# A change to a kernel

A Trainium2 kernel in raw Bass. Each change is traced through the code before it is run; then its result is given, and at the end why.

## The inputs

The reference program's inputs, by name, type and shape:

~~~text
x: float32 [128, 32, 128]
ctx_1024: float32 [128, 257, 128]
fside_BxS2_0: float32 [128, 257]
itok_BxS2_0_99: int32 [128, 257]
mask_1x1xSxS2_fk1: float32 [1, 1, 32, 257]
L0_xattn_Wq: float32 [128, 128]
L0_xattn_bq: float32 [128]
L0_xattn_Wk: float32 [128, 128]
L0_xattn_bk: float32 [128]
L0_xattn_Wv: float32 [128, 128]
L0_xattn_bv: float32 [128]
L0_xattn_Wo: float32 [128, 128]
L0_xattn_bo: float32 [128]
L0_attn_time_decay: float32 [128]
L0_attn_time_first: float32 [128]
L0_attn_key_w: float32 [128, 128]
L0_attn_value_w: float32 [128, 128]
L0_attn_recep_w: float32 [128, 128]
L0_attn_out_w: float32 [128, 128]
L0_ffn_gate_w: float32 [128, 24]
L0_ffn_gate_b: float32 [24]
L0_ffn_w1: float32 [24, 128, 512]
L0_ffn_b1: float32 [24, 512]
L0_ffn_w2: float32 [24, 512, 128]
L0_ffn_b2: float32 [24, 128]
L1_xattn_wq_w: float32 [128, 128]
L1_xattn_wq_b: float32 [128]
L1_xattn_wk_w: float32 [128, 128]
L1_xattn_wk_b: float32 [128]
L1_xattn_wv_w: float32 [128, 128]
L1_xattn_wv_b: float32 [128]
L1_xattn_dense_w: float32 [128, 128]
L1_xattn_dense_b: float32 [128]
L1_attn_Wq: float32 [128, 512]
L1_attn_Wkv: float32 [128, 1024]
L1_attn_Wo: float32 [512, 128]
L1_attn_bo: float32 [128]
L1_attn_rel_emb: float32 [32, 8]
L1_ffn_W_exp: float32 [128, 512]
L1_ffn_b_exp: float32 [512]
L1_ffn_up_weights: float32 [9, 256, 2, 2]
L1_ffn_up_bias: float32 [512]
L1_ffn_down_weights: float32 [9, 256, 2, 2]
L1_ffn_W_con: float32 [512, 128]
L1_ffn_b_con: float32 [128]
L1_ffn_down_bias: float32 [128]
L2_xattn_wq: float32 [128, 128]
L2_xattn_bq: float32 [128]
L2_xattn_wk: float32 [128, 128]
L2_xattn_bk: float32 [128]
L2_xattn_wv: float32 [128, 128]
L2_xattn_bv: float32 [128]
L2_xattn_wo: float32 [128, 128]
L2_xattn_bo: float32 [128]
L2_attn_segment_pos: int32 [8, 512]
L2_attn_a_param: float32 [128]
L2_attn_ig_w: float32 [8, 16, 16]
L2_attn_ig_b: float32 [8, 16]
L2_attn_ag_w: float32 [8, 16, 16]
L2_attn_ag_b: float32 [8, 16]
L2_ffn_Wr: float32 [128, 8]
L2_ffn_W1: float32 [8, 128, 512]
L2_ffn_b1: float32 [8, 512]
L2_ffn_W2: float32 [8, 512, 128]
L2_ffn_b2: float32 [8, 128]
L2_ffn_fw1: float32 [128, 512]
L2_ffn_fb1: float32 [512]
L2_ffn_fw2: float32 [512, 128]
L2_ffn_fb2: float32 [128]
L3_xattn_Wq: float32 [128, 128]
L3_xattn_Wk: float32 [128, 128]
L3_xattn_Wv: float32 [128, 128]
L3_xattn_Wo: float32 [128, 128]
L3_xattn_bo: float32 [128]
L3_attn_in_proj_w: float32 [384, 128]
L3_attn_in_proj_b: float32 [384]
L3_attn_out_proj_w: float32 [128, 128]
L3_attn_out_proj_b: float32 [128]
L3_ffn_gate_w: float32 [8, 128]
L3_ffn_expert_w1: float32 [8, 128, 256]
L3_ffn_expert_w2: float32 [8, 256, 128]
L3_ffn_ln_gamma: float32 [128]
L3_ffn_ln_beta: float32 [128]
~~~

## The kernel

This version passes the check below. Parts that the changes do not touch are left out, as marked.

~~~python
from contextlib import ExitStack
import concourse.bass as bass
from concourse import mybir
F32 = mybir.dt.float32
I32 = mybir.dt.int32
ACT = mybir.ActivationFunctionType
ALU = mybir.AluOpType
AX = mybir.AxisListType
P = 128
NB = 128
S = 32
KEYS = 257
TILES = NB * S // P
BPT = P // S
GT = 4
GW = GT * P
GROUPS = TILES // GT
HEADS = 16
EPS = 1e-5
# ... lines 20 to 22 left out
SLOTS = ["x0_q", "x0_k", "x0_v", "x0_o", "a0_v", "a0_r", "a0_o", "x1_q", "x1_k", "x1_v", "x1_o",
         "x2_q", "x2_k", "x2_v", "x2_o", "a2_i", "a2_a", "x3_q", "x3_k", "x3_v", "x3_o",
         "a3_q", "a3_k", "a3_v", "a3_o"] + [f"a1_{n}{c}" for n in "qkvo" for c in range(4)]
WAT = {n: i for i, n in enumerate(SLOTS)}
VECS = ["x0_bq", "x0_bk", "x0_bv", "x1_bq", "x1_bk", "x1_bv", "x2_bq", "x2_bk", "x2_bv",
        "a3_bq", "a3_bk", "a3_bv", "zero", "time_decay", "time_first", "a_param", "ig_b", "ag_b",
        "up_b0", "up_b1", "up_b2", "up_b3"]
VAT = {n: i for i, n in enumerate(VECS)}
ROWS = ["x0_bo", "x1_bo", "a1_bo", "x2_bo", "x3_bo", "a3_bo", "b_con", "down_bias", "gamma", "beta", "zero"]
RAT = {n: i for i, n in enumerate(ROWS)}
CONSTS = {"ident": 128, "group": 4, "head": 4, "later": 32, "rev": 24, "upto": 128,
# ... lines 34 to 37 left out
    CAT[_n] = (_at, _at + _w)
    _at += _w
NCONST = _at
DMA_SIGNALS = ["loaded", "ctx_loaded", "row_loaded", "w_loaded", "w_loaded0", "w_loaded1", "ct_loaded0", "ct_loaded1", "ct_loaded2",
               "ct_loaded3", "stored", "stored0", "stored1", "stored2", "stored3"] + [f"vl_loaded{j}" for j in range(8)] + \
# ... lines 43 to 49 stand in the diff
           "kv_psum", "k_psum", "k_ready", "v_ready", "s_summed", "exp_done", "pT_psum", "a_ready",
           "o_ready", "pl_psum", "pl_ready", "pT2_psum", "pT2_ready",
           "up_psum", "gelu_ready", "down_psum", "copied", "logits", "stage_ready",
           "c_turned", "c_ready", "x_turned", "xT_ready", "u_psum", "u_ready", "uT_psum", "h_ready", "yb_psum", "yb_ready", "scan_ready", "a_done", "b_done", "c_done", "d_done", "e_done", "hot_ready", "hot_used"]
class Signal:
    def __init__(self, sem, base, unit):
        self.sem, self.base, self.unit = sem, base, unit
# ... lines 57 to 69 left out
class Steps:
    def __init__(self, eng, signals, name):
        self.eng, self.signals, self.name = eng, signals, name
        self.base, self.k = signals.total[name], 0
    def link(self, ins):
        self.k += 1
        ins.then_inc(self.signals.sems[self.name], 1)
        self.eng.wait_ge(self.signals.sems[self.name], self.base + self.k)
    def count(self, ins):
        self.k += 1
        ins.then_inc(self.signals.sems[self.name], 1)
    def wait(self):
        self.eng.wait_ge(self.signals.sems[self.name], self.base + self.k)
    def loop(self, start, stop, per):
        return _StepLoop(self, start, stop, per)
    def close(self):
        self.signals.total[self.name] = self.base + self.k
class _StepLoop:
    def __init__(self, steps, start, stop, per):
        self.s, self.start, self.stop, self.per = steps, start, stop, per
# ... lines 90 to 100 left out
def program(nc, T, out):
    with ExitStack() as ctx:
        def sb(name, shape, dt=F32):
            return ctx.enter_context(nc.sbuf_tensor(name, shape, dt))
        sig = Signals(ctx, nc)
        B = [ctx.enter_context(nc.psum_tensor(f"bank{i}", [P, 512], F32)) for i in range(8)]
        X = sb("X", [P, TILES, P])
        XNT = sb("XNT", [P, TILES * P])
# ... lines 109 to 114 left out
        mean = sb("mean", [P, TILES])
        rstd = sb("rstd", [P, TILES])
        names = {}
        def hold(scope, name, shape):
            names[name] = names.get(name, 0) + 1
            return scope.enter_context(nc.sbuf_tensor(f"{name}_{names[name]}", shape, F32))
        def const(name):
            return C[:, CAT[name][0]:CAT[name][1]]
        def w(name):
            return W[:, WAT[name], :]
        def v(name):
            return V[:, VAT[name]:VAT[name] + 1]
        def r(name):
            return R[0:1, RAT[name], :]
        ident = const("ident")
# ... lines 130 to 133 left out
        with nc.Block() as block:
            @block.sync
            def _(sp):
                for dst, src in ((X, xt), (C, T["consts"])):
                    sp.dma_start(dst[:], src).then_inc(loaded.sem, 16)
                for dst, src in ((W, T["weights"]), (V, T["vecs"]), (R, T["rows"]), (GW0, T["gate0"]), (GB, T["gate0_b"]),
                                 (GW2, T["gate2"]), (GW3, T["gate3"])):
                    sp.dma_start(dst[:], src).then_inc(rest_loaded.sem, 16)
                for n, s in sig.sems.items():
                    if sig.credit[n] and n != "loaded":
# ... lines 144 to 232 stand in the diff
            with nc.Block() as block:
                @block.tensor
                def _(pe):
                    with pe.Fori(0, GROUPS // 2) as i:
                        for q in range(2):
                            g = i * 2 + q
                            for j, (dst, wt, src, bias, scale) in enumerate(jobs):
                                pe.wait_ge(*done[j](g - 1))
                                pe.matmul(B[2 * j + q][:], wt, src[:, bass.ds(g * GW, GW)],
                                          start=True, stop=True).then_inc(psum[j].sem, 1)
                @block.vector
                def _(dve):
                    with dve.Fori(0, GROUPS // 2) as i:
                        for q in range(2):
                            g = i * 2 + q
                            for j in (0, 2):
                                if j < len(jobs):
                                    dst, wt, src, bias, scale = jobs[j]
                                    dve.wait_ge(*psum[j](g + 1))
                                    dve.tensor_scalar(dst[:, bass.ds(g * GW, GW)], B[2 * j + q][:], bias, scale,
                                                      ALU.add, ALU.mult).then_inc(done[j].sem, 1)
                if len(jobs) > 1:
                    assert jobs[1][4] == 1.0
                    @block.scalar
                    def _(act):
                        with act.Fori(0, GROUPS // 2) as i:
                            for q in range(2):
                                g = i * 2 + q
                                act.wait_ge(*psum[1](g + 1))
                                act.activation(jobs[1][0][:, bass.ds(g * GW, GW)], B[2 + q][:], ACT.Identity,
                                               bias=jobs[1][3]).then_inc(done[1].sem, 1)
        def attn16(name, src, bv, bo, causal):
            with ExitStack() as c2:
# ... lines 266 to 274 stand in the diff
                e = sb2("e", [P, 2, GW])
                pt = sb2("pt", [P, 2, GW])
                m = sb2("m", [P, 2, 4, P])
                mx, sm = sb2("mx", [P, 2, 16]), sb2("sm", [P, 2, 16])
                q_built, v_turned, v_built = sig("q_built", 32), sig("v_turned", 32), sig("v_built", 32)
# ... lines 280 to 286 left out
                def masked(eng, dst, srcap, mask):
                    return eng.tensor_tensor(dst, srcap.unsqueeze(2).to_broadcast([P, BPT, 4, S]),
                                             mask.unsqueeze(1).unsqueeze(3).to_broadcast([P, BPT, 4, S]), ALU.mult)
                block = c2.enter_context(nc.Block())
                def run(eng, stages, depth):
# ... lines 292 to 343 left out
                def _(act):
                    def stages(t, q, ok):
                        if ok(t):
                            act.wait_ge(*centred(t + 1))
                            act.activation(SB[t % 4][:], SB[t % 4][:], ACT.Exp).then_inc(exp_ready.sem, 1)
                        u, z = t - 1, 1 - q
                        if ok(u):
# ... lines 351 to 354 left out
                            for j in range(4):
                                ins = act.activation(m[:, z, j, :], B[2 + z][:, j * P:(j + 1) * P], ACT.Identity,
                                                     bias=bvh[:, j:j + 1], scale=const("head")[:, j:j + 1])
# ... lines 358 to 360 left out
                def _(dve):
# ... lines 362 to 368 left out
                    def turn(t, q):
                        dve.wait_ge(*v_built(t - 1))
                        dve.transpose(vt[:, q, :], VT[:, bass.ds(t * P, P)]).then_inc(v_turned.sem, 1)
                    def stages(t, q, ok):
                        if ok(t):
# ... lines 374 to 378 left out
                            dve.tensor_tensor(sv, sv, mx[:, q, :].unsqueeze(2).to_broadcast([P, 16, S]),
                                              ALU.subtract).then_inc(centred.sem, 1)
                        u, z = t - 3, 1 - q
                        if ok(u):
                            dve.wait_ge(*y_psum(u + 1))
                            xt_ = X[:, bass.ds(u, 1), :]
                            dve.tensor_tensor(xt_, xt_, B[4 + z][:, 0:P].unsqueeze(1), ALU.add).then_inc(x_added.sem, 1)
                        if ok(t + 1):
                            turn(t + 1, 1 - q)
                        if ok(t):
                            dve.wait_ge(*exp_ready(t + 1))
                            sv = SB[t % 4][:].rearrange("p (g k) -> p g k", k=S)
                            st_.link(dve.tensor_reduce(sm[:, q, :], sv, AX.X, ALU.add))
# ... lines 392 to 397 left out
                    run(dve, stages, 3)
                    st_.close()
        def rwkv():
            with ExitStack() as c2:
# ... lines 402 to 408 stand in the diff
                ex = sb2("ex", [P, 4, S])
                bb = sb2("bb", [P, S + 1])
                den = sb2("den", [P, S])
                decay = sb2("decay", [P, 16, S])
# ... lines 413 to 421 left out
                def _(dve):
                    st_ = Steps(dve, sig, "dve_step")
# ... lines 424 to 430 left out
                    st_.wait()
# ... lines 432 to 448 left out
                    def add(g, q):
                        dve.wait_ge(*y_psum(g + 1))
                        xg = X[:, bass.ds(g * GT, GT), :]
# ... lines 452 to 470 left out
                    st_.close()
                @block.scalar
                def _(act):
                    act.wait_ge(*a_done(1))
                    act.activation(ex[:], ex[:], ACT.Exp).then_inc(b_done.sem, 1)
                    with act.Fori(0, GROUPS) as g:
                        rg = RT[:, bass.ds(g * GW, GW)]
                        act.activation(rg, rg, ACT.Sigmoid).then_inc(exp_ready.sem, 1)
                @block.tensor
                def _(pe):
                    with pe.Fori(0, GROUPS // 2) as i:
                        for q in range(2):
# ... lines 483 to 485 left out
                            for j in range(GT):
                                ins = pe.matmul(B[q][:, j * P:(j + 1) * P],
                                                y[:, q].rearrange("p b s -> p (b s)")[:, j * P:(j + 1) * P],
                                                w("a0_o"), start=True, stop=True)
                            ins.then_inc(y_psum.sem, 1)
        def rglru():
            with ExitStack() as c2:
# ... lines 493 to 499 stand in the diff
                gx = sb2("gx", [P, 2, 16, S])
                a_done, b_done = sig("a_done", 1), sig("b_done", 1)
                exp_ready, d_done, e_done = sig("exp_ready", 8), sig("d_done", 8), sig("e_done", 8)
                copied, y_done = sig("copied", 8), sig("sums_ready", 8)
# ... lines 504 to 507 left out
                def _(act):
                    st_ = Steps(act, sig, "act_step")
                    st_.link(act.activation(cp[:, 0:1], v("a_param"), ACT.Abs))
                    st_.link(act.activation(cp[:, 0:1], cp[:, 0:1], ACT.Exp, scale=-1.0))
                    act.activation(cp[:, 0:1], cp[:, 0:1], ACT.Ln, bias=1.0).then_inc(a_done.sem, 1)
                    st_.close()
                    with act.Fori(0, GROUPS) as g:
                        tok = bass.ds(g * GW, GW)
                        act.activation(GX[:, tok], GX[:, tok], ACT.Sigmoid)
                        act.activation(GA[:, tok], GA[:, tok], ACT.Sigmoid).then_inc(exp_ready.sem, 1)
                    act.wait_ge(*b_done(1))
                    with st_.loop(0, GROUPS // 2, 2) as i:
                        for q in range(2):
                            g = i * 2 + q
                            ga = GA[:, bass.ds(g * GW, GW)].rearrange("p (b s) -> p b s", s=S)
# ... lines 523 to 525 left out
                            act.activation(a2[:, q], ga, ACT.Exp, scale=cp[:, 2:3]).then_inc(d_done.sem, 1)
                            act.activation(ash[:, q], ga, ACT.Exp, scale=cp[:, 1:2]).then_inc(copied.sem, 1)
                            act.wait_ge(*e_done(g + 1))
                            st_.link(act.activation(a2[:, q], a2[:, q], ACT.Ln))
                            act.activation(a2[:, q], a2[:, q], ACT.Exp, scale=0.5).then_inc(y_done.sem, 1)
                    st_.close()
                @block.vector
                def _(dve):
# ... lines 534 to 536 left out
                    st_.wait()
# ... lines 538 to 545 left out
                    with st_.loop(0, GROUPS // 2, 20) as i:
                        for q in range(2):
# ... lines 548 to 569 left out
                            xg = X[:, bass.ds(g * GT, GT), :]
# ... lines 571 to 574 left out
                def _(pe):
                    with pe.Fori(0, GROUPS // 2) as i:
                        for q in range(2):
                            g = i * 2 + q
                            pe.wait_ge(*scan_ready(g + 1))
                            pe.wait_ge(*x_added(g - 1))
                            for j in range(GT):
                                ins = pe.transpose(B[q][:, j * P:(j + 1) * P],
                                                   p[:, q].rearrange(flat)[:, j * P:(j + 1) * P], ident)
                            ins.then_inc(y_psum.sem, 1)
        def gate_logits(G, E, gw, bias_row):
            with ExitStack() as c2:
                logits = sig("logits", 2)
                bias = hold(c2, "bias", [P, E])
# ... lines 589 to 591 left out
                def _(pe):
                    if bias_row is not None:
                        pe.matmul(B[2][:, 0:E], ones_row, bias_row, start=True, stop=True)
                    for h in range(2):
                        for j in range(HT_):
                            t = h * HT_ + j
                            ins = pe.matmul(B[h][:, j * E:(j + 1) * E], XNT[:, t * P:(t + 1) * P], gw, start=True, stop=True)
                        ins.then_inc(logits.sem, 1)
                @block.vector
                def _(dve):
# ... lines 602 to 612 left out
                    st_.wait()
# ... lines 614 to 623 left out
        def route(kind, E, gw, bias_row, chosen):
            with ExitStack() as c2:
# ... lines 626 to 637 left out
                def _(act):
                    act.wait_ge(*a_done(1))
                    if kind == "pairs":
                        act.activation(m2[:], m2[:], ACT.Exp).then_inc(b_done.sem, 1)
                    else:
                        act.activation(G[:], G[:], ACT.Exp).then_inc(b_done.sem, 1)
                if kind == "capacity":
                    @block.tensor
                    def _(pe):
                        for e in range(E):
                            pe.wait_ge(*c_done(e + 1))
                            pe.matmul(B[0][:, 0:TILES], const("upto"), elig[:], start=True, stop=True)
                            pe.matmul(B[1][:, 0:TILES], const("ones"), elig[:], start=True, stop=True)\
                                .then_inc(d_done.sem, 1)
                @block.vector
                def _(dve):
                    st_ = Steps(dve, sig, "dve_step")
                    if kind == "pairs":
# ... lines 656 to 659 left out
                        dve.tensor_tensor(m2[:], m2[:], m1[:], ALU.subtract).then_inc(a_done.sem, 1)
# ... lines 661 to 666 left out
                        st_.wait()
                    else:
                        st_.link(dve.tensor_reduce(m1[:], G[:], AX.X, ALU.max))
                        dve.tensor_tensor(G[:], G[:], bc(m1[:], E), ALU.subtract).then_inc(a_done.sem, 1)
# ... lines 671 to 680 left out
                    if kind == "capacity":
# ... lines 682 to 692 left out
                        for e in range(E):
                            st_.link(dve.tensor_tensor(keep[:], G[:, :, e], fb[:], ALU.mult))
                            dve.tensor_tensor(elig[:], G[:, :, e], keep[:], ALU.subtract).then_inc(c_done.sem, 1)
# ... lines 696 to 716 left out
        def experts(E, FC, Y, Cmb, w1, b1, w2, ready=None):
            with ExitStack() as c2:
# ... lines 719 to 726 left out
                steps = E * GROUPS
# ... lines 728 to 745 left out
                def _(sp):
                    def body(e, h, s, last):
                        sp.wait_ge(*down_psum(8 * (e - 1)))
                        sp.dma_start(W1[:, s, :], w1[bass.ds(e, 1)].rearrange("e p f -> p (e f)")).then_inc(w_loaded[s].sem, 16)
                        sp.dma_start(B1[:, s, :], b1[bass.ds(e, 1)].rearrange("e p c -> p (e c)")).then_inc(w_loaded[s].sem, 16)
                        sp.dma_start(W2[:, s], w2[bass.ds(e, 1)].rearrange("e (c p) n -> p (e c) n", p=P)).then_inc(w_loaded[s].sem, 16)
                    if ready is None:
                        over_experts(sp, body)
                @block.tensor
                def _(pe):
# ... lines 756 to 771 left out
                    def body(e, h, s, last):
                        def fn(e, g, q):
                            up(e, g + 1, 1 - q, s)
                            down(e, g, q, s)
# ... lines 776 to 787 left out
                def _(act):
                    def body(e, h, s, last):
                        if ready is None:
                            act.wait_ge(*w_loaded[s](3 * (h + 1)))
                        def fn(e, g, q):
                            n = e * GROUPS + g
                            act.wait_ge(*down_psum(n - 1))
                            for c in range(FC):
                                act.wait_ge(*up_psum(n * FC + c + 1))
                                bank = B[c if FC == 4 else 2 * q + c]
                                act.activation(H[:, q, c, :], bank[:], ACT.Gelu, bias=B1[:, s, c:c + 1])\
                                    .then_inc(gelu_ready.sem, 1)
# ... lines 800 to 802 left out
                def _(dve):
                    def body(e, h, s, last):
                        def fn(e, g, q):
# ... lines 806 to 821 left out
        def attn8():
            with ExitStack() as c2:
# ... lines 824 to 828 left out
                bias = sb2("bias", [P, 2, S])
                laterM = sb2("laterM", [P, S])
                row_loaded = sig("row_loaded", 2)
                def fetch(sp):
                    sp.dma_start(hot[:], T["buckets"]).then_inc(row_loaded.sem, 16)
                    sp.dma_start(emb[:], T["rel_emb"]).then_inc(row_loaded.sem, 16)
                norm(fetch=fetch)
                copied, a_done = sig("copied", 1), sig("a_done", 1)
                with nc.Block() as block:
                    @block.tensor
                    def _(pe):
                        pe.wait_ge(*row_loaded(2))
                        for k in range(S):
                            ins = pe.matmul(B[0][:, 8 * k:8 * k + 8], hot[:, k * P:(k + 1) * P], emb[:], start=True, stop=True)
                        ins.then_inc(a_done.sem, 1)
                    @block.vector
                    def _(dve):
# ... lines 846 to 848 left out
                        for A in range(4):
                            p = slice(32 * A, 32 * A + 32)
                            for h in range(2):
                                src = B[0][p, 0:8 * S].rearrange("p (k h) -> p h k", h=8)[:, 2 * A + h, :]
# ... lines 853 to 948 left out
                def _(dve):
                    st_ = Steps(dve, sig, "dve_step")
                    def stages(t, q, ok):
# ... lines 952 to 962 left out
                        if ok(t):
# ... lines 964 to 975 left out
                            dve.tensor_tensor(eg, eg, m.unsqueeze(2).to_broadcast([P, 8, S]), ALU.subtract).then_inc(centred.sem, 1)
# ... lines 977 to 988 left out
        def place(E, K, M, token_of, copy_of, expert_of, blocks):
            with ExitStack() as c2:
# ... lines 991 to 994 left out
                A = sb2("A", [P, TILES, E])
# ... lines 996 to 999 left out
                slot, hi, lo, name = (sb2(n, [P, K, TILES]) for n in ("slot", "hi", "lo", "name"))
# ... lines 1001 to 1020 left out
                def _(dve):
# ... lines 1022 to 1036 left out
                    st_.wait()
# ... lines 1038 to 1056 left out
                    st_.wait()
# ... lines 1058 to 1091 left out
        def sparse_experts(E, K, FC, w1, kept, W2, B1, b2s, w2_loaded, g, token_of, copy_of, expert_of, blocks, Y):
            with ExitStack() as c2:
# ... lines 1094 to 1097 left out
                with ExitStack() as c3:
# ... lines 1099 to 1120 left out
                    def _(pool):
                        pool.wait_ge(*kept(8))
# ... lines 1123 to 1150 left out
                    def _(pe):
                        pe.wait_ge(*w2_loaded)
                        second_of = {}
                        def stages(x, r_, i, ok):
# ... lines 1155 to 1157 left out
                            if ok(b):
                                pe.wait_ge(*gathered[r_](i + 1))
                                pe.wait_ge(*xT_ready(b - 1))
                                pe.transpose(B[q][:, 0:P], xb[:, r_, :], ident).then_inc(x_turned.sem, 1)
# ... lines 1162 to 1186 left out
                    def _(act):
                        act.wait_ge(*w2_loaded)
                        def stages(x, r_, i, ok):
                            b, q = x - 1, (r_ - 1) % 2
                            if ok(b):
# ... lines 1192 to 1195 left out
                                for c in range(FC):
                                    ins = act.activation(hT[:, q, c * P:(c + 1) * P], B[2 + q][:, c * P:(c + 1) * P], ACT.Gelu,
                                                         bias=B1[:, bass.ds(e, 1), c])
# ... lines 1199 to 1229 left out
                def _(sp):
                    for gr in range(GROUPS):
                        if gr >= RING:
                            sp.wait_ge(*x_added(gr - RING + 1))
                        for k in range(K):
                            sp.dma_start(yg[:, gr % RING, k], outs[:, k, gr * GT:(gr + 1) * GT, :]).then_inc(back[gr % RING].sem, 16)
                @block.vector
                def _(dve):
                    st_ = Steps(dve, sig, "dve_step")
                    for gr in range(GROUPS):
                        dve.wait_ge(*back[gr % RING](K * (gr // RING + 1)))
                        for k in range(K):
# ... lines 1242 to 1252 left out
                            if k < K - 1:
                                st_.wait()
                    st_.close()
        def moe(kind, E, K, FC, blocks, gw, bias_row, w1, b1, w2, b2, add_back, Y=None):
            with ExitStack() as c0:
# ... lines 1258 to 1265 left out
                w2_loaded, kept = sig("w2_loaded", loads), sig("rows_kept", 0)
                def fetch(sp):
                    for c in range(FC):
                        sp.dma_start(W2[:, :, c, :], w2[:, c * P:(c + 1) * P, :].rearrange("e p n -> p e n"))\
                            .then_inc(w2_loaded.sem, 16)
                    sp.dma_start(B1[:], b1.rearrange("e p c -> p e c")).then_inc(w2_loaded.sem, 16)
                    if b2 is not None:
                        sp.dma_start(b2s[:].rearrange("p e n -> p (e n)"),
                                     b2.rearrange("e n -> (e n)").unsqueeze(0).to_broadcast([P, E * P])).then_inc(w2_loaded.sem, 16)
                with ExitStack() as c1:
                    XN = hold(c1, "XN", [P, TILES, P])
# ... lines 1277 to 1281 left out
        def key_rows():
            with ExitStack() as c2:
# ... lines 1284 to 1289 left out
                def _(sp):
                    sp.dma_start(fs[:], T["key_weights"]).then_inc(row_loaded.sem, 16)
                    sp.dma_start(ti[:], T["key_tokens"]).then_inc(row_loaded.sem, 16)
                    sp.wait_ge(*b_done(1))
                    sp.dma_start(T["rows_x2"], fs[:]).then_inc(stored.sem, 16)
                    sp.wait_ge(*c_done(1))
                    sp.dma_start(T["rows_x3"], tk[:, 0, :]).then_inc(stored.sem, 16)
                    sp.dma_start(T["rows_keep"], tk[:, 1, :]).then_inc(stored.sem, 16)
                    sp.wait_ge(*stored(3))
                @block.scalar
                def _(act):
                    act.wait_ge(*a_done(1))
                    act.activation(fs[:], fs[:], ACT.Ln).then_inc(ln_done.sem, 1)
                @block.vector
                def _(dve):
                    st_ = Steps(dve, sig, "dve_step")
# ... lines 1306 to 1312 left out
                    dve.tensor_scalar(fs[:], fs[:], -40 * 0.6931471805599453, None, ALU.add).then_inc(b_done.sem, 1)
                    st_.close()
        def xattn(name):
            bias = name != "x3"
            with ExitStack() as c2:
# ... lines 1318 to 1324 stand in the diff
                qb = sb2("qb", [P, 2, 4, S])
                kT = sb2("kT", [P, 2, KEYS])
                vs = sb2("vs", [P, 8, 2 * P])
                vl = sb2("vl", [P, 8, P])
# ... lines 1329 to 1336 left out
                per_load = 1 + (rows is not None) + (keep is not None)
# ... lines 1338 to 1414 left out
                def _(pe):
# ... lines 1416 to 1419 left out
                    def stages(x, r_, i, ok):
# ... lines 1421 to 1434 left out
                        if ok(b):
                            pe.wait_ge(*loads[j](per_load * (i * (U // 4) + r_ // 4 + 1)))
                            pe.wait_ge(*k_ready(b))
                            pe.matmul(B[4][:, 0:KEYS], w(name + "_k"), ct[j][:], start=True, stop=True).then_inc(k_psum.sem, 1)
# ... lines 1439 to 1451 left out
                        if ok(b):
                            pe.transpose(B[7][:, 0:P], sx[:, j].rearrange("p h k -> p (h k)")[:, 32:1056:8], ident).then_inc(pl_psum.sem, 1)
# ... lines 1454 to 1477 left out
                def _(act):
                    def stages(x, r_, i, ok):
# ... lines 1480 to 1488 left out
                        if ok(b):
                            act.wait_ge(*pT2_psum(b + 1))
                            act.wait_ge(*av_psum(b - 1))
                            act.copy(pt[:, q, 1, :], B[7][:]).then_inc(pT2_ready.sem, 1)
# ... lines 1493 to 1495 left out
                        if ok(b):
                            if keep is None:
                                act.wait_ge(*k_psum(b + 1))
                                act.wait_ge(*scores(4 * (b - 1)))
                                act.activation(kT[:, q, :], B[4][:, 0:KEYS], ACT.Identity, bias=v(name + "_bk")).then_inc(k_ready.sem, 1)
                            else:
                                act.wait_ge(*kv_psum(b + 1))
                                act.wait_ge(*av_psum(b - 7))
                                act.copy(vs[:, r_, :], B[5][:, 0:2 * P]).then_inc(v_ready.sem, 1)
# ... lines 1505 to 1578 left out
        def butterfly_ffn():
            H2 = 512
            with ExitStack() as c2:
# ... lines 1582 to 1584 left out
                with ExitStack() as c3:
# ... lines 1586 to 1590 left out
                    def fetch(sp):
                        sp.dma_start(wb[:], T["up_wb"]).then_inc(row_loaded.sem, 16)
                        sp.dma_start(ub[:, 0, :], T["b_exp"]).then_inc(row_loaded.sem, 16)
                        sp.dma_start(wu[:], T["up_w"].rearrange("s n -> (s n)").unsqueeze(0).to_broadcast([P, 9 * 2 * H2])
                                     .rearrange("p (s n) -> p s n", s=9)).then_inc(ready_early.sem, 16)
                        sp.dma_start(wd[:], T["down_w"].rearrange("s n -> (s n)").unsqueeze(0).to_broadcast([P, 9 * 2 * H2])
                                     .rearrange("p (s n) -> p s n", s=9)).then_inc(ready_early.sem, 16)
                        sp.dma_start(U[:], T["W_exp"]).then_inc(ready_early.sem, 16)
                        sp.dma_start(D[:], T["W_conT"]).then_inc(ready_early.sem, 16)
# ... lines 1600 to 1607 left out
                    def _(sp):
                        sp.wait_ge(*b_done(1))
                        for k in range(4):
                            sp.dma_start(ubt[k * S:(k + 1) * S, :], ub[:, 0, 4 * k:4 * k + 4]).then_inc(spread.sem, 16)
# ... lines 1612 to 1619 left out
                    def _(dve):
# ... lines 1621 to 1623 left out
                        for s in range(5):
                            for o in range(2):
                                st_.count(product(dve, tb[0:16, :], ub[0:16, 0, :], wb[0:16, s, :], o))
                            st_.wait()
                            st_.link(pair_sum(dve, ub[0:16, 0, :], tb[0:16, :], 1 << s))
                        st_.link(dve.transpose(ub[:, 1, :], ub[:, 0, :]))
                        for s in range(5, 9):
                            st = 1 << (s - 5)
                            for o in range(2):
                                st_.count(product(dve, tb[:, 0:S], ub[:, 1, 0:16], wb[:, s, 0:S], o))
                            st_.wait()
# ... lines 1635 to 1639 left out
                        for s in range(9):
# ... lines 1641 to 1644 left out
                            st_.wait()
                            st_.count(pair_sum(dve, U[:], tu[:], up_st))
                            st_.count(pair_sum(dve, D[:], td_[:], down_st))
                            st_.wait()
# ... lines 1649 to 1658 left out
                    def _(pe):
                        pe.matmul(B[2][:, 0:P], ones_row, r("b_con"), start=True, stop=False)
                        pe.matmul(B[2][:, 0:P], ones_row, r("down_bias"), start=False, stop=True)
                        pe.wait_ge(*c_done(1))
                        for c in range(4):
                            ins = pe.transpose(B[0][:, c * P:(c + 1) * P], D[:, c * P:(c + 1) * P], ident)
                        ins.then_inc(d_done.sem, 1)
                experts(1, 4, X, None, None, None, None, ready=(W1, W2, B1))
        def norm_affine_add(Y):
            with ExitStack() as c2:
                def sb2(n, shape):
                    return hold(c2, n, shape)
                st, var, dif = sb2("stats", [P, TILES, 6]), sb2("var", [P, TILES]), sb2("dif", [P, TILES])
                gb = sb2("gb", [P, 2, P])
                yn = sb2("yn", [P, 2, GT, P])
                var_ready, rstd_ready, a_done = sig("var_ready", 1), sig("rstd_ready", 1), sig("a_done", 1)
# ... lines 1675 to 1677 left out
                def _(pe):
                    pe.matmul(B[0][:, 0:P], ones_row, r("gamma"), start=True, stop=True)
                    pe.matmul(B[0][:, P:2 * P], ones_row, r("beta"), start=True, stop=True).then_inc(a_done.sem, 1)
                @block.scalar
                def _(act):
                    st_ = Steps(act, sig, "act_step")
                    act.wait_ge(*var_ready(1))
                    st_.link(act.activation(var[:], var[:], ACT.Ln))
                    act.activation(rstd[:], var[:], ACT.Exp, scale=-0.5).then_inc(rstd_ready.sem, 1)
                    st_.close()
                @block.vector
                def _(dve):
# ... lines 1690 to 1695 left out
                    st_.wait()
# ... lines 1697 to 1702 left out
                    dve.scalar_tensor_tensor(out=var[:], in0=dif[:], scalar=0.25, in1=var[:],
                                             op0=ALU.mult, op1=ALU.add).then_inc(var_ready.sem, 1)
                    dve.wait_ge(*rstd_ready(1))
                    with st_.loop(0, GROUPS // 2, 12) as i:
                        for q in range(2):
                            g = i * 2 + q
                            for j in range(GT):
                                t = g * GT + j
                                st_.count(dve.tensor_scalar(yn[:, q, j, :], Y[:, bass.ds(t, 1), :], mean[:, bass.ds(t, 1)],
                                                            rstd[:, bass.ds(t, 1)], ALU.subtract, ALU.mult))
                            st_.wait()
                            st_.link(dve.tensor_tensor(yn[:, q], yn[:, q], gb[:, 0, :].unsqueeze(1).to_broadcast([P, GT, P]), ALU.mult))
                            st_.link(dve.tensor_tensor(yn[:, q], yn[:, q], gb[:, 1, :].unsqueeze(1).to_broadcast([P, GT, P]), ALU.add))
                            xg = X[:, bass.ds(g * GT, GT), :]
                            dve.tensor_tensor(xg, xg, yn[:, q], ALU.add).then_inc(x_added.sem, 1)
                    st_.close()
                @block.sync
                def _(sp):
                    with sp.Fori(0, GROUPS) as g:
                        sp.wait_ge(*x_added(g + 1))
                        sp.dma_start(ot[:, bass.ds(g * GT, GT), :], X[:, bass.ds(g * GT, GT), :]).then_inc(stored.sem, 16)
                    sp.wait_ge(*stored(8))
        with ExitStack() as c0:
            ctx0 = hold(c0, "ctx0", [P, TILES * P])
            ctx_loaded = sig("ctx_loaded", 1)
            norm(fetch=lambda sp: sp.dma_start(ctx0[:], T["ctx_causal"]).then_inc(ctx_loaded.sem, 16))
            with nc.Block() as block:
                @block.sync
                def _(sp):
# ... lines 1732 to 1753 stand in the diff
            moe("first", 8, 1, 2, TILES + 8 - 1, GW3[:], None, T["L3_w1"], T["L3_b1"], T["L3_w2"], None, False, Y)
            norm_affine_add(Y)
def layout(inputs):
    import numpy as np
    a = {k: np.asarray(x) for k, x in inputs.items()}
# ... lines 1759 to 1769 left out
    ws["a0_v"], ws["a0_r"], ws["a0_o"] = a["L0_attn_value_w"].T, a["L0_attn_recep_w"].T, a["L0_attn_out_w"].T
# ... lines 1771 to 1773 left out
    for i, n in enumerate("qkv"):
# ... lines 1775 to 1836 left out
    for s in range(9):
        st = 1 << s
# ... lines 1839 to 1850 left out
def kernel(**inputs):
# ... lines 1852 to 1856 left out
    T = {}
    feed = {}
    for name, a in arrays.items():
        a = np.ascontiguousarray(a)
        feed[f"in_{name}"] = a
        T[name] = nc.dram_tensor(f"in_{name}", a.shape, mybir.dt.from_np(a.dtype), kind="ExternalInput").ap()
    for name in ("rows_x2", "rows_x3", "rows_keep"):
        T[name] = nc.dram_tensor(name, (NB, KEYS), F32).ap()
    T["last_v"] = nc.dram_tensor("last_v", (NB, 4 * P), F32).ap()
    T["token_rows"] = nc.dram_tensor("token_rows", (TILES * P, P), F32).ap()
    T["copy_outs"] = nc.dram_tensor("copy_outs", ((2 * TILES + MAX_BLOCKS) * P, P), F32).ap()
# ... lines 1868 to 1871 left out
~~~

## The check

Each version is built for the chip and then run in the instruction-level simulator with its race detector on. The run must end, and the outputs must be finite and agree with the reference within bounds. A version can fail by a data race, a semaphore race, a deadlock, NaN or inf, wrong values, a read of memory that it has not written, or a refusal by the build. The simulator fills memory that was never written with NaN and refuses most reads of bytes that still belong to an earlier tile.

## Change 1, to the kernel above

~~~diff
--- before.py
+++ after.py
@@ -43,7 +43,7 @@
               ["rows_kept", "w2_loaded"]
 POOL_DMA_SIGNALS = [f"gathered{j}" for j in range(4)] + [f"scattered{j}" for j in range(4)]
 SIGNALS = ["dve_passed", "pe_passed", "act_passed", "dve_step", "act_step", "pool_step",
-           "var_ready", "rstd_ready", "xn_ready", "xnT_psum", "xnT_ready",
+           "var_ready", "rstd_ready", "stat_ready", "xn_ready", "xd_ready", "xnT_psum", "xnT_ready",
            "proj_psum0", "proj_psum1", "proj_psum2", "proj_done0", "proj_done1", "proj_done2",
            "q_built", "v_turned", "v_built", "scores", "centred", "exp_ready", "sums_ready", "probs_ready", "pT_ready",
            "av_psum", "heads_ready", "y_psum", "x_added",
@@ -144,89 +144,116 @@
                         sp.sem_inc(s, sig.credit[n])
                 sp.sem_inc(sig.sems["loaded"], sig.credit["loaded"])
                 sp.wait_ge(*loaded(2))
-        def norm(add_back=False, XN=None, fetch=None):
+        def norm(add_back=False, XN=None, fetch=None, jobs=()):
             with ExitStack() as c2:
+                HT = TILES // 2
+                NA = (5, 6, 5, 6)[len(jobs)]
                 st = hold(c2, "stats", [P, TILES, 6])
-                var = hold(c2, "var", [P, TILES])
-                dif = hold(c2, "dif", [P, TILES])
-                xn = hold(c2, "xn", [P, 2, GT, P]) if XN is None else XN[:].rearrange("p (g j) d -> p g j d", j=GT)
-                var_ready, rstd_ready = sig("var_ready", 1), sig("rstd_ready", 1)
-                xn_ready, xnT_psum, xnT_ready = sig("xn_ready", 8), sig("xnT_psum", 8), sig("xnT_ready", 8)
-                kept = sig("rows_kept", 8 if XN is not None else 0)
+                var, dif, nmr = (hold(c2, n, [P, TILES]) for n in ("var", "dif", "nmr"))
+                nhalf = hold(c2, "nhalf", [P, HT])
+                xn = hold(c2, "xn", [P, TILES, P]) if XN is None else XN
+                var_ready, rstd_ready, stat_ready = (sig(n, 2) for n in ("var_ready", "rstd_ready", "stat_ready"))
+                xa_ready, xd_ready = sig("xn_ready", NA), sig("xd_ready", GROUPS - NA)
+                xnT_psum, xnT_ready = sig("xnT_psum", GROUPS), sig("xnT_ready", GROUPS)
+                psum = [sig(f"proj_psum{j}", GROUPS) for j in range(len(jobs))]
+                done = [sig(f"proj_done{j}", GROUPS) for j in range(len(jobs))]
+                kept = sig("rows_kept", GROUPS if XN is not None else 0)
                 block = c2.enter_context(nc.Block())
-                if fetch or XN is not None:
-                    @block.sync
-                    def _(sp):
-                        if XN is not None:
-                            rows = T["token_rows"].rearrange("(t p) d -> p t d", p=P)
-                            for g in range(GROUPS):
-                                sp.wait_ge(*xn_ready(g + 1))
-                                sp.dma_start(rows[:, g * GT:(g + 1) * GT, :], XN[:, g * GT:(g + 1) * GT, :]).then_inc(kept.sem, 16)
-                        if fetch:
-                            fetch(sp)
-                def groups(eng, fn, steps=None, per=0):
+                def wait_normed(eng, g):
+                    eng.wait_ge(*(xa_ready(g + 1) if g < NA else xd_ready(g - NA + 1)))
+                @block.sync
+                def _(sp):
                     if XN is not None:
+                        rows = T["token_rows"].rearrange("(t p) d -> p t d", p=P)
                         for g in range(GROUPS):
-                            fn(g, g, g % 2)
-                    else:
-                        with (steps.loop(0, GROUPS // 2, per) if steps else eng.Fori(0, GROUPS // 2)) as i:
-                            for q in range(2):
-                                fn(i * 2 + q, q, q)
+                            wait_normed(sp, g)
+                            sp.dma_start(rows[:, g * GT:(g + 1) * GT, :], XN[:, g * GT:(g + 1) * GT, :]).then_inc(kept.sem, 16)
+                    if fetch:
+                        fetch(sp)
+                @block.gpsimd
+                def _(pool):
+                    for h in range(2):
+                        hs = slice(h * HT, (h + 1) * HT)
+                        pool.wait_ge(*var_ready(h + 1))
+                        pool.tensor_tensor(rstd[:, hs], var[:, hs], nhalf[:], ALU.pow).then_inc(rstd_ready.sem, 1)
                 @block.vector
                 def _(dve):
                     st_ = Steps(dve, sig, "dve_step")
-                    with st_.loop(0, 2, TILES // 2) as i:
-                        for j in range(TILES // 2):
-                            t = i * (TILES // 2) + j
-                            st_.count(dve.bn_stats(st[:, bass.ds(t, 1), :], X[:, bass.ds(t, 1), :]))
-                    st_.wait()
-                    st_.count(dve.tensor_tensor(mean[:], st[:, :, 1], st[:, :, 4], ALU.add))
-                    st_.count(dve.tensor_tensor(dif[:], st[:, :, 1], st[:, :, 4], ALU.subtract))
-                    st_.link(dve.tensor_tensor(var[:], st[:, :, 2], st[:, :, 5], ALU.add))
-                    st_.count(dve.tensor_scalar(mean[:], mean[:], 0.5, None, ALU.mult))
-                    st_.count(dve.tensor_scalar(var[:], var[:], 1.0 / P, EPS, ALU.mult, ALU.add))
-                    st_.link(dve.tensor_tensor(dif[:], dif[:], dif[:], ALU.mult))
-                    st_.close()
-                    dve.scalar_tensor_tensor(out=var[:], in0=dif[:], scalar=0.25, in1=var[:],
-                                             op0=ALU.mult, op1=ALU.add).then_inc(var_ready.sem, 1)
-                    dve.wait_ge(*rstd_ready(1))
-                    def normed(g, slot, q):
-                        if XN is None:
-                            dve.wait_ge(*xnT_psum(g - 1))
-                        for j in range(GT):
-                            t = g * GT + j
-                            ins = dve.tensor_scalar(xn[:, slot, j, :], X[:, bass.ds(t, 1), :], mean[:, bass.ds(t, 1)],
-                                                    rstd[:, bass.ds(t, 1)], ALU.subtract, ALU.mult)
-                            if j == GT - 1:
-                                ins.then_inc(xn_ready.sem, 1)
-                            if add_back and j < GT - 1:
-                                st_.count(ins)
-                        if add_back:
-                            dve.wait_ge(*xn_ready(g + 1))
-                            xg = X[:, bass.ds(g * GT, GT), :]
-                            st_.count(dve.tensor_tensor(xg, xg, xn[:, slot], ALU.add))
-                    groups(dve, normed, st_, 8 if add_back else 0)
+                    st_.count(dve.memset(nhalf[:], -0.5))
+                    for h in range(2):
+                        hs = slice(h * HT, (h + 1) * HT)
+                        for t in range(h * HT, (h + 1) * HT):
+                            st_.count(dve.bn_stats(st[:, t:t + 1, :], X[:, t:t + 1, :]))
+                        st_.wait()
+                        st_.count(dve.tensor_tensor(mean[:, hs], st[:, hs, 1], st[:, hs, 4], ALU.add))
+                        st_.count(dve.tensor_tensor(dif[:, hs], st[:, hs, 1], st[:, hs, 4], ALU.subtract))
+                        st_.link(dve.tensor_tensor(var[:, hs], st[:, hs, 2], st[:, hs, 5], ALU.add))
+                        st_.count(dve.tensor_scalar(mean[:, hs], mean[:, hs], 0.5, None, ALU.mult))
+                        st_.count(dve.tensor_scalar(var[:, hs], var[:, hs], 1.0 / P, EPS, ALU.mult, ALU.add))
+                        st_.link(dve.tensor_tensor(dif[:, hs], dif[:, hs], dif[:, hs], ALU.mult))
+                        dve.scalar_tensor_tensor(out=var[:, hs], in0=dif[:, hs], scalar=0.25, in1=var[:, hs],
+                                                 op0=ALU.mult, op1=ALU.add).then_inc(var_ready.sem, 1)
+                    for h in range(2):
+                        hs = slice(h * HT, (h + 1) * HT)
+                        dve.wait_ge(*rstd_ready(h + 1))
+                        ins = dve.scalar_tensor_tensor(out=nmr[:, hs], in0=mean[:, hs], scalar=-1.0, in1=rstd[:, hs],
+                                                       op0=ALU.mult, op1=ALU.mult)
+                        ins.then_inc(stat_ready.sem, 1)
+                    for k in range(GROUPS):
+                        if NA + k < GROUPS:
+                            for j in range(GT):
+                                t = (NA + k) * GT + j
+                                ins = dve.tensor_scalar(xn[:, t, :], X[:, t, :], mean[:, t:t + 1], rstd[:, t:t + 1],
+                                                        ALU.subtract, ALU.mult)
+                                if j < GT - 1:
+                                    st_.count(ins)
+                            ins.then_inc(xd_ready.sem, 1)
+                        for j in (0, 2):
+                            if j < len(jobs):
+                                to, wt, frm, bias, scale = jobs[j]
+                                dve.wait_ge(*psum[j](k + 1))
+                                dve.tensor_scalar(to[:, k * GW:(k + 1) * GW], B[2 + 2 * j + k % 2][:], bias, scale,
+                                                  ALU.add, ALU.mult).then_inc(done[j].sem, 1)
+                    if add_back:
+                        for g in range(GROUPS):
+                            wait_normed(dve, g)
+                            xg = X[:, g * GT:(g + 1) * GT, :]
+                            st_.count(dve.tensor_tensor(xg, xg, xn[:, g * GT:(g + 1) * GT, :], ALU.add))
                     st_.close()
                 @block.scalar
                 def _(act):
-                    st_ = Steps(act, sig, "act_step")
-                    act.wait_ge(*var_ready(1))
-                    st_.link(act.activation(var[:], var[:], ACT.Ln))
-                    act.activation(rstd[:], var[:], ACT.Exp, scale=-0.5).then_inc(rstd_ready.sem, 1)
-                    st_.close()
-                    def turned(g, slot, q):
-                        act.wait_ge(*xnT_psum(g + 1))
-                        act.copy(XNT[:, bass.ds(g * GW, GW)], B[q][:]).then_inc(xnT_ready.sem, 1)
-                    groups(act, turned)
+                    for k in range(GROUPS + 3):
+                        if k < NA:
+                            act.wait_ge(*stat_ready(1 if k < GROUPS // 2 else 2))
+                            for t in range(k * GT, (k + 1) * GT):
+                                ins = act.activation(xn[:, t, :], X[:, t, :], ACT.Identity, bias=nmr[:, t:t + 1], scale=rstd[:, t:t + 1])
+                            ins.then_inc(xa_ready.sem, 1)
+                        g = k - 1
+                        if 0 <= g < GROUPS:
+                            act.wait_ge(*xnT_psum(g + 1))
+                            act.copy(XNT[:, g * GW:(g + 1) * GW], B[g % 2][:]).then_inc(xnT_ready.sem, 1)
+                        g = k - 3
+                        if len(jobs) > 1 and 0 <= g < GROUPS:
+                            to, wt, frm, bias, scale = jobs[1]
+                            assert scale == 1.0
+                            act.wait_ge(*psum[1](g + 1))
+                            act.activation(to[:, g * GW:(g + 1) * GW], B[4 + g % 2][:], ACT.Identity, bias=bias).then_inc(done[1].sem, 1)
                 @block.tensor
                 def _(pe):
-                    def turn(g, slot, q):
-                        pe.wait_ge(*xn_ready(g + 1))
-                        pe.wait_ge(*xnT_ready(g - 1))
-                        for j in range(GT):
-                            ins = pe.transpose(B[q][:, j * P:(j + 1) * P], xn[:, slot, j, :], ident)
-                        ins.then_inc(xnT_psum.sem, 1)
-                    groups(pe, turn)
+                    for k in range(GROUPS + 1):
+                        if k < GROUPS:
+                            wait_normed(pe, k)
+                            pe.wait_ge(*xnT_ready(k - 1))
+                            for j in range(GT):
+                                ins = pe.transpose(B[k % 2][:, j * P:(j + 1) * P], xn[:, k * GT + j, :], ident)
+                            ins.then_inc(xnT_psum.sem, 1)
+                        g = k - 1
+                        if g >= 0 and jobs:
+                            pe.wait_ge(*xnT_ready(g + 1))
+                            for j, (to, wt, frm, bias, scale) in enumerate(jobs):
+                                pe.wait_ge(*done[j](g - 1))
+                                pe.matmul(B[2 + 2 * j + g % 2][:], wt, frm[:, g * GW:(g + 1) * GW],
+                                          start=True, stop=True).then_inc(psum[j].sem, 1)
         def project(jobs):
             psum = [sig(f"proj_psum{j}", 8) for j in range(len(jobs))]
             done = [sig(f"proj_done{j}", 8) for j in range(len(jobs))]
@@ -266,9 +293,13 @@
                 def sb2(n, shape):
                     return hold(c2, n, shape)
                 QT, KT, VT = sb2("QT", [P, TILES * P]), sb2("KT", [P, TILES * P]), sb2("VT", [P, TILES * P])
-                project([(QT, w(name + "_q"), XNT, v(name + "_bq"), 8 ** -0.5),
-                         (KT, w(name + "_k"), src, v(name + "_bk"), 1.0),
-                         (VT, w(name + "_v"), src, v("zero"), 1.0)])
+                jobs = [(QT, w(name + "_q"), XNT, v(name + "_bq"), 8 ** -0.5),
+                        (KT, w(name + "_k"), src, v(name + "_bk"), 1.0),
+                        (VT, w(name + "_v"), src, v("zero"), 1.0)]
+                if src is XNT:
+                    norm(jobs=jobs)
+                else:
+                    project(jobs)
                 mask4x = sb2("mask4x", [P, BPT, 4, S])
                 qb, kb, vb = (sb2(n, [P, 2, BPT, 4, S]) for n in ("qb", "kb", "vb"))
                 vt = sb2("vt", [P, 2, P])
@@ -402,7 +433,7 @@
                 def sb2(n, shape):
                     return hold(c2, n, shape)
                 VT, RT = sb2("VT", [P, TILES * P]), sb2("RT", [P, TILES * P])
-                project([(VT, w("a0_v"), XNT, v("zero"), 1.0), (RT, w("a0_r"), XNT, v("zero"), 1.0)])
+                norm(jobs=[(VT, w("a0_v"), XNT, v("zero"), 1.0), (RT, w("a0_r"), XNT, v("zero"), 1.0)])
                 pp = sb2("pp", [P, S + 1])
                 relu_td = sb2("relu_td", [P, S])
                 low = sb2("low", [P, S])
@@ -493,7 +524,7 @@
                 def sb2(n, shape):
                     return hold(c2, n, shape)
                 GX, GA = sb2("GX", [P, TILES * P]), sb2("GA", [P, TILES * P])
-                project([(GX, w("a2_i"), XNT, v("ig_b"), 1.0), (GA, w("a2_a"), XNT, v("ag_b"), 1.0)])
+                norm(jobs=[(GX, w("a2_i"), XNT, v("ig_b"), 1.0), (GA, w("a2_a"), XNT, v("ag_b"), 1.0)])
                 cp = sb2("cp", [P, 4])
                 inner, first = sb2("inner", [P, 16, S]), sb2("first", [P, 16, S])
                 a2, ash, p, u = (sb2(n, [P, 2, 16, S]) for n in ("a2", "ash", "p", "u"))
@@ -1318,7 +1349,7 @@
                 def sb2(n, shape):
                     return hold(c2, n, shape)
                 QT = sb2("QT", [P, TILES * P])
-                project([(QT, w(name + "_q"), XNT, v(name + "_bq" if bias else "zero"), 8 ** -0.5)])
+                norm(jobs=[(QT, w(name + "_q"), XNT, v(name + "_bq" if bias else "zero"), 8 ** -0.5)])
                 ct = [sb2("ct", [P, KEYS]) for _ in range(4)]
                 rows = [sb2("rows", [P, KEYS]) for _ in range(4)] if name != "x1" else None
                 keep = [sb2("keep", [P, KEYS]) for _ in range(4)] if name == "x3" else None
@@ -1732,22 +1763,16 @@
                     sp.wait_ge(*ctx_loaded(1))
                     sp.wait_ge(*rest_loaded(7))
             attn16("x0", ctx0, "x0_bv", "x0_bo", True)
-        norm()
         rwkv()
         moe("pairs", 24, 2, 4, 2 * TILES + 24 - 1, GW0[:], GB[:], T["L0_w1"], T["L0_b1"], T["L0_w2"], T["L0_b2"], True)
         key_rows()
-        norm()
         xattn("x1")
         attn8()
         butterfly_ffn()
-        norm()
         xattn("x2")
-        norm()
         rglru()
         moe("capacity", 9, 2, 4, 2 * TILES + 9 - 1, GW2[:], None, T["L2_w1"], T["L2_b1"], T["L2_w2"], T["L2_b2"], False)
-        norm()
         xattn("x3")
-        norm()
         attn16("a3", XNT, "a3_bv", "a3_bo", False)
         with ExitStack() as c0:
             Y = hold(c0, "Y", [P, TILES, P])
~~~

### Trace

1. The hunks, in order.
 - Signals: adds "stat_ready" and "xd_ready".
 - `norm`: two halves of statistics, a new Pool body doing `ALU.pow`, new `nmr` and `nhalf`, a full `xn` of [P, 32, 128]. Normalising is split between ScalarE and VectorE. Transposes use B[0..1], and the projections of `jobs` use B[2..7].
 - `attn16`, `rwkv`, `rglru`, `xattn`: `norm(jobs=...)` replaces `project`. `attn16` keeps `project` when `src` is not XNT.
 - Main body: five `norm()` calls before these parts go, plus the one before `attn16("a3")`; the `norm` with the ctx0 fetch stays.

2. Constants: TILES = 32, GROUPS = 8, GW = 512, HT = 16. NA is 5, 6, 5, 6 for 0, 1, 2, 3 jobs. `xn_ready` gets NA increments from ScalarE (`if k < NA`), and `xd_ready` gets 8 - NA from VectorE (`if NA + k < GROUPS`). For NA = 5, k = 0, 1, 2 make groups 5, 6, 7, which is 3 increments. For NA = 6, k = 0, 1 make 2. The declared totals agree. `xnT_psum`, `xnT_ready`, `psum[j]` and `done[j]` each get 8; var, rstd and stat get 2 each.

3. Is the statistics chain ordered on VectorE itself? The memset of `nhalf` and 16 `bn_stats` are counted, 17 in all, and `st_.wait()` follows. Mean sum, difference and variance sum are then counted, the last by `link`, which waits for all 20. Halving of mean, scaling of var and squaring of dif end in another `link`, which waits for 23. So `var[:, hs] = 0.25*dif + var` reads finished bytes, and the later `nmr` reads a finished mean. The second half writes other columns of `st`, `mean`, `dif` and `var`.

4. Pool waits `var_ready(h + 1)`, and that increment follows the wait covering the memset, so `nhalf` is written by then. `rstd[:, hs] = pow(var, nhalf)` takes [P, 16] fp32 SBUF operands, not PSUM, so the engine's memory rule holds. The Trainium skill does not say whether Pool has a power operation. No printed line forbids it; this remains an uncertainty rather than a finding. Each Q7 core reads only its own 16 partitions, which VectorE wrote, so the warning about consecutive Pool instructions does not apply.

5. Could a reader take `rstd` or `nmr` too early? VectorE waits `rstd_ready(h + 1)` before forming `nmr`, then increments `stat_ready`. ScalarE uses `stat_ready(1 if k < GROUPS // 2 else 2)`. Groups 0 to 3 are tiles 0 to 15, the first half; groups 4 and 5 need the second. Pool's write is ordered before ScalarE's read through VectorE's wait. VectorE's own normalising starts at tile 20 or 24, after it has waited `rstd_ready(2)`. Both waits therefore cover what they guard. Arithmetically, `rstd*X + (-mean*rstd)` equals `(X - mean)*rstd` apart from rounding.

6. Only the fourth ScalarE activation of a group increments `xn_ready`. ScalarE's queue is strict FIFO, as the Trainium skill's PSUM page puts it, and the consumers wait for the last instruction of the group. On VectorE the first three of four are counted in `dve_step` and the last in `xd_ready`. `wait_normed` for g = 5 with NA = 5 asks `xd_ready(1)`, and for g = 7 it asks `xd_ready(3)`: exact.

7. PSUM reuse. Transposes of group k write B[k % 2] after `xnT_ready(k - 1)`, meaning copies 0 to k-2 are done; at k = 2 copy 0 has left B[0]. Projection g writes `B[2 + 2 * j + g % 2]` after `done[j](g - 1)`. Group 2 thus waits for evacuation of group 0 from the same bank. Readers match: job 1 is read at `B[4 + g % 2]`, jobs 0 and 2 at banks 2, 3 and 6, 7. One output is 512 fp32, exactly a bank. No two engines meet in a bank unordered. At k = 0 the argument -1 appears, as in the earlier `xnT_psum(g - 1)` and `xnT_ready(g - 1)`; the credits are in left-out lines, but `norm` already used this argument for xnT_ready and `project` used it for `done`.

8. Do the in-order queues lock with three jobs? ScalarE at k = 1 normalises group 1, then waits `xnT_psum(1)`, which PE k = 0 gives. PE k = 1 transposes group 1, then needs `xnT_ready(1)` for matmuls of group 0; ScalarE k = 1 gives it. ScalarE k = 2 copies group 1. ScalarE k = 3 copies group 2 (PE k = 2 transposes), then waits `psum[1](1)`, already issued in PE k = 1. PE k = 3 matmuls group 2 after `xnT_ready(3)` and `done[1](1)`, both made by ScalarE k = 3.

9. Middle: PE k = 6 needs `xd_ready(1)`, made at VectorE k = 0 before its first psum wait. PE k = 7 needs `xd_ready(2)`, made at VectorE k = 1, after only `psum(1)` was needed. For two jobs, group 7 is made at VectorE k = 2 after `psum[0](2)`, from PE k = 2. Last: PE k = 8 needs `xnT_ready(8)` and `done[1](6)`. ScalarE k = 8 copies group 7 and then does job group 5, whose psum came at PE k = 6. ScalarE k = 9, 10 finish groups 6 and 7. No cycle appears.

10. Add-back: `X` is overwritten by VectorE after `wait_normed(dve, g)`, when ScalarE's or VectorE's reads of that group's `X` and writes of `xn` are complete. With XN given, the sync queue stores XN rows after the same wait and nothing rewrites XN within `norm`. `kept` still gets 8 stores, matching `kept(8)`. Taking away the old `xnT_psum(g - 1)` wait on VectorE is sound because `xn` now has a slot for every tile and no slot is rewritten.

11. Removed `norm()` calls: each consumer now makes XNT itself before its matmuls, with `frm` read only after `xnT_ready(g + 1)`. `src is XNT` holds for "a3"; "x0" keeps its preceding norm and `project`. X after `key_rows` is the same X, so the later position does not change the statistics. The weights were waited for by `rest_loaded(7)` earlier.

12. Space: `xn` grows from 4 KiB to 16 KiB per partition. At "a3", QT, KT and VT are 48 KiB, X and XNT 32, W 41*512 B = 20.5, so the visible sum with `xn` is about 117 KiB plus small tables, against about 208. Inside `butterfly_ffn` and `attn8` the totals cannot be formed because allocations are left out. `norm`'s scope closes before the later allocations. The sync body is empty where there is no fetch and no XN; nothing then depends on it.

13. Weighing: no missing wait, wrong bank or cycle was found. The riskiest new access is ScalarE's read of Pool-written `rstd`, closed by `dve.wait_ge(*rstd_ready(h + 1))` ahead of the `stat_ready` increment. The remaining doubts are Pool's power operation and the unseen space in `butterfly_ffn`, both build matters. The forecast is a pass.

Verdict before the run: it passes the check (chance of passing: 85 in 100).

### Result

The version passed the check. It also gave the right result on a Trainium2 chip.

## Why change 1 passed

A near version failed with a data race:

~~~text
RaceCondition: Single-core race (core 0)
READ(nhalf_1) without proper synchronization with prior op WRITE(nhalf_1) which is Pool instruction #5, but this READ is only synchronized with Pool instructions through #4.
Prior Instruction I-174 :  PL Memset out=[dt.float32@nhalf_1_set:[[16, 128], [1, 16]]] mode=Const constant=3204448256 
Current Instruction I-176 :  PL TensorTensor wait:S[var_ready]>=17 out=[dt.float32@rstd_set:[[32, 128], [1, 16]]] in=[dt.float32@var_1_set:[[32, 128], [1, 16]], dt.float32@nhalf_1_set:[[16, 128], [1, 16]]] op=AluOpType.pow  update:S[rstd_ready]++1
~~~

From that version to this one:

~~~diff
--- before.py
+++ after.py
@@ -173,5 +173,4 @@
                 @block.gpsimd
                 def _(pool):
-                    pool.memset(nhalf[:], -0.5)
                     for h in range(2):
                         hs = slice(h * HT, (h + 1) * HT)
@@ -181,4 +180,5 @@
                 def _(dve):
                     st_ = Steps(dve, sig, "dve_step")
+                    st_.count(dve.memset(nhalf[:], -0.5))
                     for h in range(2):
                         hs = slice(h * HT, (h + 1) * HT)
~~~

The easiest place to break is the new constant `nhalf`, which the Pool instruction `pool.tensor_tensor(rstd[:, hs], var[:, hs], nhalf[:], ALU.pow)` reads as its second operand.

Here VectorE writes it with `st_.count(dve.memset(nhalf[:], -0.5))`. The memset and the first 16 `bn_stats` make 17 counted steps. The next `st_.wait()` holds VectorE until all 17 are complete, and only later does `scalar_tensor_tensor` increment `var_ready`. Pool's `pool.wait_ge(*var_ready(h + 1))` therefore orders both operands, `var` and `nhalf`, before the power.

The near version had `pool.memset(nhalf[:], -0.5)` on Pool itself, with no increment and no wait on it. Its message names the pair: I-174, the Memset with constant 3204448256 (the bits of -0.5), and I-176, the TensorTensor, whose only wait is `S[var_ready]>=17`. That wait covers VectorE's work and says nothing of Pool instruction #5. The read was "only synchronized with Pool instructions through #4".

The deciding rule comes from the message: program order on Pool does not count as ordering a write before a later Pool read. The Trainium skill's GPSIMD engine reference likewise says that completion gates only what waits on the instruction's semaphore and does not hold back the next Pool instruction. The near version on a chip: not run.

The trace in hindsight. The forecast was right. Step 4 decided it: "that increment follows the wait covering the memset, so `nhalf` is written by then", which is exactly the order that the near version lacked. Step 13 named the read of `rstd` as the riskiest access, though the near version's fault lay in `nhalf`.



Step 7 left the argument -1 to credits in left-out lines, and step 12 could not form the space totals in `butterfly_ffn` and `attn8`. The pass settles both for this build. It also settles step 4's doubt about a power operation on Pool: the kernel built, passed the check and gave the right result on a chip.

To carry over. When a change has a Pool instruction read a freshly filled constant, find which engine fills it and which semaphore wait covers that write. An earlier place in Pool's own program is not enough, while a wait on another engine's later increment is, if that engine first waited for its fill.
